# A change to a kernel

A Trainium2 kernel in Tile. Each change is traced through the code before it is run; then its result is given, and at the end why.

## The inputs

From the reference program:

~~~python
kernel_name = 'mk_decoder_postln_d1_seqx_r8_9e42a9'
~~~

The reference program's inputs, by name, type and shape:

~~~text
x: float32 [8, 128, 512]
ctx_4096: float32 [8, 128, 512]
L0_attn_scales_q: float32 [4, 4096]
L0_attn_scales_k: float32 [4, 1024]
L0_attn_scales_v: float32 [4, 1024]
L0_attn_scales_o: float32 [32, 512]
L0_attn_qw_q: int32 [512, 4096]
L0_attn_qw_k: int32 [512, 1024]
L0_attn_qw_v: int32 [512, 1024]
L0_attn_qw_o: int32 [4096, 512]
L0_xattn_Wq: float32 [512, 512]
L0_xattn_bq: float32 [512]
L0_xattn_Wk: float32 [512, 512]
L0_xattn_bk: float32 [512]
L0_xattn_Wv: float32 [512, 512]
L0_xattn_bv: float32 [512]
L0_ffn_weight: float32 [512, 512]
L0_ffn_lora_A: float32 [8, 512, 16]
L0_ffn_lora_B: float32 [8, 16, 512]
L0_ffn_gw1: float32 [32, 512]
L0_ffn_gb1: float32 [32]
L0_ffn_ln_gamma: float32 [32]
L0_ffn_ln_beta: float32 [32]
L0_ffn_gw2: float32 [8, 32]
L0_ffn_gb2: float32 [8]
~~~

## The kernel

This version passes the check below. Parts that the changes do not touch are left out, as marked.

~~~python
import math
from contextlib import ExitStack
import concourse.bass as bass
import concourse.tile as tile
from concourse import mybir
from concourse.bass import ts
from concourse.masks import make_causal_mask, make_identity
from concourse._compat import with_exitstack
F32 = mybir.dt.float32
F32R = mybir.dt.float32r
BF16 = mybir.dt.bfloat16
I32 = mybir.dt.int32
AF = mybir.ActivationFunctionType
ALU = mybir.AluOpType
AX = mybir.AxisListType
PSUM = bass.MemoryType.PSUM
P = 128
B, S, D = 8, 128, 512
N = B * S
KT = D // P
NH, NKV, HD = 32, 8, 128
REP = NH // NKV
COLS = (REP + 2) * HD
ZERO = 8.0
XH, XD = 16, 32
NE, R, TOPK = 8, 16, 2
GH = 4 * NE
FW = D + NE * R + GH
CAPACITY = int(3.0 * N / NE)
ALPHA = 1.0 / R
EPS = 1e-5
NEG = -1e30
HALF = 4
HN = HALF * S
LOAD = 10
OTHERS = {mybir.EngineType.DVE, mybir.EngineType.Activation, mybir.EngineType.Pool}
ORDERED = OTHERS | {mybir.EngineType.PE}
LEAD = 2
PROBS_AT = (24, 28)
AHEAD = 12
O_AT = (11, 13, 23, 25)
W_AT = (16, 17, 18, 23)
X_AT = (14, 15, 16, 17)
RAMP = 11
XL_ON = 'gvgv'
VALUES_FIRST = 12
VALUES_AT = (3, 3, 3, 3, 3, 3, 2)
SCORE_BANKS = ('sc', 'tr', 'av', 'po', 'proj', 'proj')
EARLY_AT = 8
POPS = 2
LATE_GROUPS = (4, 4)
SUM_ORDER = (0, 1, 2)
DIRECT = (6,)
FACTORS_AT = (1, 2)
WEIGH0_ON = 'vvgg'
WEIGH1_ON = 'vvgg'
LADD_AT = 4
GSUM_ON = 'g'
AV_SEQ = 'LENAXJfBWWfKffPWWGHhh'
GATES = ((0, 4, 'tr'), (4, 2, 'sc'), (6, 1, 'po'), (7, 1, 'tr'))
GATE_IN = 5
LATE_SOFT = 6
EVACUATE = (5, 6, 7)
EVACUATE_ON = 'a'
LAST = (0, 1, 3, 4, 5, 2, 6, 7)
AGAIN = ((0, 'av'), (1, 'po'))
END_SEQ = 'ffffffXfffkeNElffPwwfffgofGhTTffOTTffcfhCrrttussWFtFftUtFFDFDFDFDFDDDD'
TURNS = (1, 1, 2, 2, 2)
LOW_ON = 'vggg'
SOFT_ON = 'v'
EARLY_TURNS = ((0, 0, 3, 'av'), (0, 3, 3, 'po'), (1, 0, 3, 'av'), (1, 3, 3, 'po'))
APPLY_ON = 'ppppppav'
WEIGH_ON = 'vvgg'
FIRST_WEIGHED = (2, 0, 3, 1)
SEQUENCE = 'TppApOVpOpOp'
WINDOW = (8, 7, 6, 3)
D_PL = 2
D_CL = 3
D_EXP = 3
D_NORM = 6
D_COS = 4
D_SIN = 10
D_Q = 10
D_ACC = 0
D_STAT = 3
D_POW = 3
D_APPLY = 8
D_W = 6
D_OH = 3
D_OL = 6
D_VT = 6
S_PL = 3
S_CL = 5
S_EXP = 3
S_NORM = 7
S_COS = 3
S_SIN = 10
S_Q = 10
S_ACC = 0
S_W = 6
S_OH = 3
S_OL = 8
S_VT = 6
S_LOAD = 11
STARTING = 1
DELAYS = {
# ... lines 107 to 120 left out
FC = 'vvvvvvvvvv'
FQ = 'vgggvggggv'
FS = 'gvvvvvvvvv'
FO = 'gggg'
# ... lines 125 to 127 left out
FIRST_ON = {"cos": FC, "q": FQ, "sin": FS, "ol": FO}
THEN_ON = {"cos": "v", "q": "g", "sin": "g", "ol": "g"}
BANKS = {"proj": 4, "sc": 1, "tr": 1, "av": 1, "po": 1}
def f32(ap):
    return ap.bitcast(F32)
@with_exitstack
def decoder_kernel(ctx: ExitStack, tc: tile.TileContext, a: dict, out: bass.AP):
    nc = tc.nc
    const = ctx.enter_context(tc.tile_pool(name="const", bufs=1))
    stat = ctx.enter_context(tc.tile_pool(name="stat", bufs=4))
    banks = ctx.enter_context(tc.tile_pool(name="banks", bufs=1, space=PSUM))
    def bank(tag, name, shape=(P, 512)):
        return banks.tile(
            list(shape), F32, tag=tag, name=name, bufs=BANKS[tag]
        )
    def pool(name, side="left", bufs=1):
        cm = tc.tile_pool(name=name, bufs=bufs, side=side)
        return cm, cm.__enter__()
    def close(cm):
        cm.__exit__(None, None, None)
    ident = const.tile([P, P], F32, name="ident")
    make_identity(nc, ident)
    acc = const.tile([P, B, D], F32, name="acc")
    first = stat.tile([P, 1], F32, tag="first", name="first", bufs=1)
    causal = const.tile([P, P], BF16, name="causal")
    tables = const.tile([P, 4, S], F32, name="tables")
    cos_t = {m: tables[:, i, :] for i, m in enumerate("kq")}
    sin_t = {m: tables[:, 2 + i, :] for i, m in enumerate("kq")}
    scales = const.tile([P, NKV, REP + 2, KT], F32, name="scales")
    minus_half = const.tile([P, 1], F32, name="minus_half")
# ... lines 158 to 161 left out
    nc.scalar.activation(first[:], minus_half[:], AF.Exp)
    def split(hi, lo, src, lo_engine=None):
        nc.scalar.copy(hi, src)
        (lo_engine or nc.vector).tensor_tensor(lo, src, f32(hi), ALU.subtract)
    def split2(hi, lo, src, n=1):
        nc.scalar.copy(hi, src)
        later(n, lambda: nc.vector.tensor_tensor(lo, src, f32(hi), ALU.subtract))
    def statistics(x, name, wait=0, aggregations=None):
        st = stat.tile([P, 6], F32, tag="bn", name=f"bn_{name}")
        nc.vector.bn_stats(st[:], x)
        mv = stat.tile([P, 2], F32, tag="mv", name=f"mv_{name}")
# ... lines 173 to 176 left out
        rstd = stat.tile([P, 1], F32, tag="rstd", name=f"rstd_{name}")
        def power():
            nc.gpsimd.tensor_scalar(rstd[:], mv[:, 1:2], EPS, None, ALU.add)
            nc.gpsimd.tensor_tensor(rstd[:], rstd[:], minus_half[:], ALU.pow)
# ... lines 181 to 185 left out
    def normalised(x, name):
        st = stat.tile([P, 6], F32, tag="bn", name=f"bn_{name}")
        nc.vector.bn_stats(st[:], x)
        mv = stat.tile([P, 2], F32, tag="mv", name=f"mv_{name}")
        nc.vector.bn_aggr(mv[:], st[:])
        rstd = stat.tile([P, 1], F32, tag="rstd", name=f"rstd_{name}")
        nc.vector.tensor_scalar(rstd[:], mv[:, 1:2], EPS, None, ALU.add)
        nc.gpsimd.tensor_tensor(rstd[:], rstd[:], minus_half[:], ALU.pow)
        nmr = stat.tile([P, 1], F32, tag="nmr", name=f"nmr_{name}")
        nc.gpsimd.tensor_scalar(nmr[:], mv[:, 0:1], rstd[:], -1.0, ALU.mult, ALU.mult)
        return lambda: nc.scalar.activation(x, x, AF.Identity, scale=rstd[:], bias=nmr[:])
    def layernorm(dst, t, tag, wait=0):
        mv, rstd = statistics(acc[:, t, :], f"{tag}{t}", wait)
        return lambda: nc.vector.tensor_scalar(dst, acc[:, t, :], mv[:, 0:1], rstd[:], ALU.subtract, ALU.mult)
    delayed, slot, starting, instance = [], [0], [True], {}
    def later(n, f, projects=False):
        if slot[0] == 0 or n == 0:
            return f()
        delayed.append((slot[0] + n, f, projects))
    def delay(name):
        return DELAYS[name][0 if starting[0] else 1]
    def engine(name):
        n = instance[name] = instance.get(name, -1) + 1
        first = FIRST_ON[name]
        return nc.vector if (first[n] if n < len(first) else THEN_ON[name]) == "v" else nc.gpsimd
    def tick():
        slot[0] += 1
        due = sorted((d for d in delayed if d[0] <= slot[0]), key=lambda d: d[0])
        delayed[:] = [d for d in delayed if d[0] > slot[0]]
        for d in due:
            d[1]()
    def flush(of=(False, True)):
        while any(d[2] in of for d in delayed):
            d = min((d for d in delayed if d[2] in of), key=lambda d: d[0])
            delayed.remove(d)
            d[1]()
# ... lines 222 to 224 left out
    xh = xp.tile([P, KT, N], F32R, name="xh")
    xl = xp.tile([P, KT, N], F32R, name="xl")
    def load_qkv(g, w, kt):
        raw = proj.tile([P, COLS], I32, tag="raw", name=f"raw{g}_{kt}", bufs=3)
        nc.sync.dma_start(raw[:], a["qkv"][g, kt])
        for i in range(2):
            c = ts(i, COLS // 2)
            later(delay("load") + delay("w") * i, lambda c=c: nc.scalar.activation(w[:, kt, c], raw[:, c], AF.Copy, bias=-ZERO), True)
    def load_o(g, woh, wol, i):
        raw = proj.tile([P, D], I32, tag="oraw", name=f"oraw{g}_{i}", bufs=2)
        sc = proj.tile([P, D], F32, tag="osc", name=f"osc{g}_{i}", bufs=2)
        nc.sync.dma_start(raw[:], a["qw_o"][ts(g * REP + i, P), :])
        nc.sync.dma_start(sc[:], a["scales_o"][g * REP + i, :].partition_broadcast(P))
        w = proj.tile([P, D], F32, tag="ow", name=f"ow{g}_{i}", bufs=2)
        hi, lo = woh[:, i, :], wol[:, i, :]
        later(delay("load"), lambda: nc.vector.scalar_tensor_tensor(w[:], raw[:], ZERO, sc[:], ALU.subtract, ALU.mult), True)
        later(delay("load") + delay("oh"), lambda: nc.scalar.copy(hi, w[:]), True)
        later(delay("load") + delay("ol"), lambda: engine("ol").tensor_tensor(lo, w[:], f32(hi), ALU.subtract), True)
    def projection(g, hf, w, j, dst, then=None):
        n = f"{g}_{hf}_{j}"
        parts = []
        def whole(kt):
            if kt == 0:
                parts.append(bank("proj", f"ps{n}"))
            for i, (y, x) in enumerate(((w[:, kt, ts(j, HD)], xh), (w0_low(j)[:, kt, :], xh), (w[:, kt, ts(j, HD)], xl))):
                nc.tensor.matmul(
                    parts[0][:], y, x[:, kt, ts(hf, HN)], start=(kt == 0 and i == 0), stop=(kt == KT - 1 and i == 2)
                )
            if kt == KT - 1:
                nc.scalar.copy(dst, parts[0][:])
                if then:
                    then()
        if g == 0:
            return [lambda kt=kt: whole(kt) for kt in range(KT)]
        def group(kt):
# ... lines 260 to 265 left out
            if kt == 0:
                p = proj.tile([P, HN], F32, tag="part", name=f"part{n}", bufs=4)
# ... lines 268 to 275 left out
    def table(x):
        return x.unsqueeze(1).to_broadcast([P, HALF, S])
    def seqs(x):
        return x.rearrange("p (b s) -> p b s", b=HALF)
    def roped(g, hf, w, j, dst, m):
        n = f"{g}_{hf}_{j}"
        h = HD // 2
        x = proj.tile([P, HN], F32, tag="x", name=f"x{n}", bufs=3)
        def rope():
            sw = proj.tile([P, HN], F32, tag="sw", name=f"sw{n}", bufs=3)
            nc.sync.dma_start(sw[0:h], x[h:P])
            nc.sync.dma_start(sw[h:P], x[0:h])
            t = proj.tile([P, HN], F32, tag="t", name=f"t{n}", bufs=2)
            later(delay("cos"), lambda: engine("cos").tensor_tensor(seqs(t[:]), seqs(x[:]), table(cos_t[m]), ALU.mult), True)
            later(delay("sin"), lambda: engine("sin").tensor_tensor(seqs(sw[:]), seqs(sw[:]), table(sin_t[m]), ALU.mult), True)
            later(delay("q"), lambda: engine("q").tensor_tensor(dst, t[:], sw[:], ALU.add), True)
        return projection(g, hf, w, j, x[:], rope)
    def values(g, hf, w, vh, vl):
        n = f"{g}_{hf}"
        x = proj.tile([P, HN], F32, tag="x", name=f"xv{n}", bufs=3)
        def turn():
            tr = bank("tr", f"trv{n}", (P, HALF, HD))
            for t in range(HALF):
                nc.tensor.transpose(tr[:, t, :], x[:, ts(t, S)], ident[:])
            split2(vh[:], vl[:], tr[:])
        return projection(g, hf, w, REP + 1, x[:], lambda: later(delay("vt"), turn, True))
    def projections(g, hf, w, wo):
        n = f"{g}_{hf}"
        q = att.tile([P, REP, HN], F32, tag="q", name=f"q{n}", bufs=2)
        k = att.tile([P, HN], F32, tag="k", name=f"k{n}", bufs=2)
        vh = att.tile([P, HALF, HD], F32R, tag="vh", name=f"vh{n}", bufs=2)
        vl = att.tile([P, HALF, HD], F32R, tag="vl", name=f"vl{n}", bufs=2)
        units = roped(g, hf, w, REP, k[:], "k")
        for r in (REP - 1, *range(REP - 1)):
            units += roped(g, hf, w, r, q[:, r, :], "q")
        units += values(g, hf, w, vh, vl)
        return {"q": q, "k": k, "vh": vh, "vl": vl, "wo": wo}, units
    def attention_probs(g, b, t):
        j, n = b % HALF, f"{g}_{b}"
        sc = bank("sc", f"sc{n}", (P, REP, S))
        for r in range(REP):
            nc.tensor.matmul(sc[:, r, :], t["q"][:, r, ts(j, S)], t["k"][:, ts(j, S)], start=True, stop=True)
        nmx = stat.tile([P, REP], F32, tag="nmx", name=f"nmx{n}")
        p = att.tile([P, REP, S], F32, tag="p", name=f"p{n}", bufs=LEAD + 1)
# ... lines 320 to 324 left out
        den = stat.tile([P, REP], F32, tag="den", name=f"den{n}")
        rden = stat.tile([P, REP], F32, tag="rden", name=f"rden{n}")
        def exponentials():
            for r in range(REP):
                nc.scalar.activation(
                    p[:, r, :], p[:, r, :], AF.Exp, scale=-1.0, bias=nmx[:, r : r + 1],
                    accum_out=den[:, r : r + 1],
                )
        def normalise():
            nc.vector.reciprocal(rden[:], den[:])
            nc.gpsimd.tensor_tensor(p[:], p[:], rden[:].unsqueeze(2).to_broadcast([P, REP, S]), ALU.mult)
# ... lines 336 to 338 left out
    def attention_turn(g, b, p):
        n = f"{g}_{b}"
        tr = bank("tr", f"tr{n}", (P, REP, S))
        for r in range(REP):
            nc.tensor.transpose(tr[:, r, :], p[:, r, :], ident[:])
        ph = att.tile([P, REP, S], F32R, tag="ph", name=f"ph{n}", bufs=2)
        pl = att.tile([P, REP, S], F32R, tag="pl", name=f"pl{n}", bufs=2)
        split2(ph[:], pl[:], tr[:], delay("pl"))
        return ph, pl
    def attention_values(g, b, t, ph, pl):
        j, n = b % HALF, f"{g}_{b}"
        av = bank("av", f"av{n}", (P, REP, S))
        terms = ((t["vh"], ph), (t["vl"], ph), (t["vh"], pl))
        for i, (v, pt) in enumerate(terms):
            nc.tensor.matmul(av[:], v[:, j, :], pt[:], start=(i == 0), stop=(i == 2))
        ch = att.tile([P, REP, S], F32R, tag="ch", name=f"ch{n}", bufs=2)
        cl = att.tile([P, REP, S], F32R, tag="cl", name=f"cl{n}", bufs=2)
        split2(ch[:], cl[:], av[:], delay("cl"))
        return ch, cl
    def attention_out(g, b, t, ch, cl):
        woh, wol = t["wo"]
        po = []
# ... lines 361 to 371 left out
                    def normalise():
                        later(D_APPLY, layernorm(acc[:, b, :], b, "a", D_POW))
                    later(n, normalise)
        return [lambda i=i, c=c, w=w: part(i, c, w) for i, (c, w) in enumerate(((ch, woh), (ch, wol), (cl, woh)))]
    def new_qkv(g):
        return proj.tile([P, KT, COLS], F32R, tag="w", name=f"w{g}", bufs=2)
    def new_o(g):
        return tuple(att.tile([P, REP, D], F32R, tag=f"wo{m}", name=f"wo{m}{g}", bufs=2) for m in "hl")
    w, wo = new_qkv(0), new_o(0)
    wraw = proj.tile([P, KT, COLS], I32, tag="w", name="wraw", bufs=2)
    xraw = [
        att.tile([P, KT, HN], F32, tag=tag, name=f"xraw{hf}", bufs=2) for hf, tag in enumerate(("q", "woh"))
# ... lines 384 to 386 left out
    def load_x(hf, k):
        nc.sync.dma_start(xraw[hf][:, ts(k, 2), :], xview[:, ts(k, 2), ts(hf, HN)])
    def split_x(hf, kt):
        split(xh[:, kt, ts(hf, HN)], xl[:, kt, ts(hf, HN)], xraw[hf][:, kt, :], nc.gpsimd if (XL0_ON, XL_ON)[hf][kt] == "g" else None)
    w0_q = att.tile([P, REP, D], F32R, tag="wol", name="w0_q", bufs=2)
    w0_kv = proj.tile([P, KT, 2 * HD], F32R, name="w0_kv")
    def w0_low(j):
        return w0_q[:, :, ts(j, HD)] if j < REP else w0_kv[:, :, ts(j - REP, HD)]
    PIECES = [(slice(2 * i, 2 * i + 2), REP - 1, 2) for i in range(2)]
# ... lines 396 to 400 left out
    def load_w0(n):
        kts, j, m = PIECES[n]
        c = slice(j * HD, (j + m) * HD)
        nc.sync.dma_start(wraw[:, kts, c], wview[0][:, kts, c])
    def piece(x, n):
        return x.rearrange("p (k c) -> p k c", c=PIECES[n][2] * HD)
    def spread(n, tag):
        ps = bank(tag, f"spread{n}")[:, : sizes[n]]
        nc.tensor.matmul(ps, one_row, spread_w0[:1, starts[n] : starts[n + 1]], start=True, stop=True)
        return piece(ps, n)
    def load_spread(n0, n1):
        c = slice(starts[n0], starts[n1])
        nc.sync.dma_start(spread_w0[:, c], a["scales_first"][0, c].partition_broadcast(P))
    def scale_w0(n, scs):
        kts, j, m = PIECES[n]
        c = slice(j * HD, (j + m) * HD)
        x = piece(proj.tile([P, HN], F32, tag="part", name=f"scaled{n}", bufs=4)[:, : sizes[n]], n)
# ... lines 418 to 434 left out
    causal32 = proj.tile([P, P], F32, tag="x", name="causal32", bufs=3)
    make_causal_mask(nc, causal32, NEG)
    nc.vector.tensor_copy(causal[:], causal32[:])
    gw2 = const.tile([GH + 1, NE], F32, name="gw2")
    xb = {m: const.tile([P, KT], F32, name=f"xb{m}") for m in "kq"}
    rows = {"gb1": const.tile([P, GH], F32, name="row_gb1")}
    columns = {m: const.tile([GH, 1], F32, name=f"column_{m}") for m in ("gamma", "beta")}
    def load_small():
        nc.sync.dma_start(gw2[:], a["gw2T"])
        for m in "kq":
            nc.sync.dma_start(xb[m][:], a[f"b{m}T"])
        for m in columns:
            nc.sync.dma_start(columns[m][:], a[m])
        nc.sync.dma_start(rows["gb1"][:], a["gb1"].partition_broadcast(P))
    late, values_late = [], []
    xk = {"w": {}}
    def stage(m, tag):
        raw = xk["raw" + m] = att.tile([P, KT, D], F32, tag=tag, name=f"xwraw{m}", bufs=2)
        nc.sync.dma_start(raw[:], a[f"W{m}T"].rearrange("(k p) n -> p k n", p=P))
    def weights(m, work, n):
        w = xk["w"][m] = {p: work.tile([P, KT, D], F32R, tag=f"xw{m}{p}", name=f"xw{m}{p}") for p in "hl"}
        for kt in range(KT):
            c = w["h"][:, kt, :], w["l"][:, kt, :], xk["raw" + m][:, kt, :], nc.gpsimd
            later(n + 4 * kt, lambda c=c: split(*c))
    def open_keys():
        close(xp_cm)
        xk["wcm"], work = pool("xwk")
        weights("k", work, 2)
        raw = xk["ctx0"] = att.tile([P, KT, HN], F32, tag="q", name="ctxraw0", bufs=2)
        nc.sync.dma_start(raw[:], a["ctxT"].rearrange("(k p) n -> p k n", p=P)[:, :, ts(0, HN)])
    def open_cross():
        close(proj_cm)
        xk["kvcm"], kv = pool("xkv", "right")
        xk["kT"] = [kv.tile([P, KT, HN], F32, tag=f"kT{hf}", name=f"xkT{hf}") for hf in range(1)]
        raw = xk["ctx1"] = kv.tile([P, KT, HN], F32, tag="kT1", name="ctxraw1")
        nc.sync.dma_start(raw[:], a["ctxT"].rearrange("(k p) n -> p k n", p=P)[:, :, ts(1, HN)])
        bv_raw = att.tile([P, HN], F32, tag="k", name="bv_raw", bufs=2)[:2, :]
        nc.sync.dma_start(bv_raw, a["bv"].partition_broadcast(2))
        bias = kv.tile([2, D], F32R, name="bv_rows")
        both = kv.tile([2, P], F32R, name="both_rows")
        xk["cm"], work = pool("xwork", "right")
        c = xk["c"] = {
            m: [work.tile([P, HALF, KT, S], F32R, tag=f"c{m}{hf}", name=f"ctx{m}{hf}") for hf in range(2)] for m in "hl"
        }
        w = xk["w"]
        def bias_rows():
            nc.scalar.activation(both[:], ident[:2, :], AF.Copy, bias=1.0, scale=0.0)
            nc.scalar.copy(bias[:], bv_raw)
            nc.vector.tensor_tensor(bv_raw, bv_raw, f32(bias[:]), ALU.subtract)
            nc.vector.tensor_scalar(bias[:], f32(bias[:]), ident[:2, 0:1], None, ALU.mult)
            nc.vector.scalar_tensor_tensor(bias[:], bv_raw, ident[:2, 1:2], f32(bias[:]), ALU.mult, ALU.add)
        def context(hf, n):
            for kt in range(KT):
                x = (
                    c["h"][hf][:, :, kt, :],
                    c["l"][hf][:, :, kt, :],
                    seqs(xk[f"ctx{hf}"][:, kt, :]),
                    nc.gpsimd if kt % 2 else nc.vector,
                )
                later(n + 3 * kt, lambda x=x: split(*x))
        def keys(hf, o):
            half_c = {m: x[hf].rearrange("p b k s -> p k b s") for m, x in c.items()}
            def dst():
                if len(xk["kT"]) == hf:
                    xk["kT"].append(kv.tile([P, KT, HN], F32, tag=f"kT{hf}", name=f"xkT{hf}"))
                return xk["kT"][hf][:, o, :]
            return x_projection(dst, "k", w["k"], half_c, hf, o)
# ... lines 502 to 504 left out
            def part(kt):
                if kt == 0:
                    bk.append(bank("proj", f"pxv{t}"))
                for i, (x, y) in enumerate((("h", "h"), ("h", "l"), ("l", "h"))):
                    nc.tensor.matmul(
                        bk[0][:], c[x][hf][:, j, kt, :], w["v"][y][:, kt, :], start=(kt == 0 and i == 0), stop=False
                    )
                if kt == KT - 1:
                    nc.tensor.matmul(bk[0][:], both[:], bias[:], start=False, stop=True)
                    nc.scalar.copy(values_of(t), bk[0][:])
# ... lines 515 to 525 left out
    def values_of(t):
        hf, j = divmod(t, HALF)
        if len(xk["v"]) == hf:
            pl, tag = ((xk["kv"], "v"), (xk["work"], "ch0"))[hf]
            xk["v"].append(pl.tile([P, HALF, D], F32, tag=tag, name=f"xv{hf}"))
        return xk["v"][hf][:, j, :]
# ... lines 532 to 549 left out
    def half(h):
        g, hf = divmod(h, 2)
        if g not in o_w:
            o_w[g] = new_o(g)
        return projections(g, hf, qkv_w[g], o_w[g])
    ctx.enter_context(tc.manual_schedule(engines=ORDERED))
    slot[0] = 1
# ... lines 557 to 595 left out
    def at(s):
        g, b = divmod(s, B)
        return g, b, halves[s // HALF]
# ... lines 599 to 636 left out
        slots = SEQUENCE.count("p")
        done = 0
        for i, what in enumerate(SEQUENCE):
# ... lines 640 to 664 left out
    x1 = [
        {m: p.tile([P, KT, HN], F32R, tag=f"x1{m}", name=f"x1{m}{hf}") for m in "hl"}
        for hf, p in enumerate((e2, xq))
    ]
    qT = xq.tile([P, KT, N], F32, name="xqT")
    wq = {m: xq.tile([P, KT, D], F32R, name=f"xwq{m}") for m in "hl"}
    def load_wq(kt):
        raw = xr.tile([P, D], F32, tag="raw", name=f"xwraw{kt}", bufs=2)
        nc.sync.dma_start(raw[:], a["WqT"][ts(kt, P), :])
        return lambda: split(wq["h"][:, kt, :], wq["l"][:, kt, :], raw[:], nc.gpsimd)
    turn_n = [0]
    def other_bank(name, shape=(P, 512)):
        turn_n[0] += 1
        return bank(("sc", "tr", "av", "po")[turn_n[0] % 4], name, shape)
    def transposed(tr, t):
        for kt in range(KT):
            nc.tensor.transpose(tr[:, kt, :], acc[:, t, ts(kt, P)], ident[:])
        return tr
# ... lines 683 to 692 left out
        tr = transposed(other_bank(f"tr_x1{t}", (P, KT, S)), t)
# ... lines 694 to 698 left out
    def chunk(hf, m, rg):
        return (hf * KT + m) * 4 + rg
    def scores_of(c):
        k = c // 4
        if k not in quads:
            memory = {4: (e2, "x1h"), 5: (e2, "x1l"), 6: (xk["work"], "cl0"), 7: (xk["work"], "cl1")}
            if k in memory:
                pl, tag = memory[k]
                quads[k] = pl.tile([P, 4, HALF, S], F32, tag=tag, name=f"E{k}")
            else:
                quads[k] = ep.tile([P, 4, HALF, S], F32, tag=f"E{k}", name=f"E{k}")
        return quads[k][:, c % 4]
    xscale = 1.0 / math.sqrt(XD)
    LATE = len(LATE_GROUPS)
    EARLY = (2 * XH - sum(LATE_GROUPS)) // 4
    GROUPS = EARLY + LATE
    SIZES = (4,) * EARLY + LATE_GROUPS
    FIRST = [sum(SIZES[:i]) for i in range(GROUPS + 1)]
    gmax = ep.tile([P, EARLY, S], F32, name="gmax")
    gsum = ep.tile([P, EARLY, S], F32, name="gsum")
    lmax = ep.tile([P, 1 + LATE, S], F32, name="lmax")
    mx = ep.tile([P, S], F32, name="xmx")
    tops, lsum, sums, added, order, at_end = {}, [], {}, {}, list(SUM_ORDER), []
    def group_of(c):
        return next(i for i in range(GROUPS) if c < FIRST[i + 1])
    def max_of(gi):
        return gmax[:, gi, :] if gi < EARLY else lmax[:, gi - EARLY + 1, :]
    def late_sum(k, terms, n):
        sums.setdefault(k, (n, []))[1].extend(terms)
    def add_up():
        while order and order[0] in sums:
# ... lines 730 to 740 left out
    def across(x, n=HALF):
        return x.unsqueeze(1).to_broadcast([P, n, S])
    def by_token(x):
        return x.rearrange("p m s -> p s m")
# ... lines 745 to 759 left out
    def cross_scores(hf, m, rg):
        c = chunk(hf, m, rg)
        gi = group_of(c)
        i = c - FIRST[gi]
        if rg == 0:
            cross_products(hf, m)
        if i == 0:
            tops[gi] = xq.tile([P, HALF, S], F32, tag="top", name=f"top{gi}", bufs=1)
            nc.scalar.copy(tops[gi][:], burst[c][:])
        else:
            nc.vector.tensor_tensor(tops[gi][:], tops[gi][:], burst[c][:], ALU.max)
    def close_group(gi):
# ... lines 772 to 774 left out
        part = None if direct else ep.tile([P, HALF, S], F32, tag="part", name=f"part{gi}", bufs=1)
        e = [scores_of(c0 + i) for i in range(n)]
        def minus(i):
            nc.vector.tensor_tensor(e[i], burst.pop(c0 + i)[:], across(max_of(gi)), ALU.subtract)
        def exponential(i):
            nc.scalar.activation(e[i], e[i], AF.Exp, scale=xscale)
        def add(i):
            if direct:
                late_sum(gi - EARLY + 1, [e[i][:, j, :] for j in range(HALF)], n * HALF)
            elif i:
                (nc.gpsimd if early else nc.vector).tensor_tensor(
                    part[:], e[0] if i == 1 else part[:], e[i], ALU.add
                )
        def total():
            if early:
                nc.gpsimd.tensor_tensor(part[:, :2, :], part[:, :2, :], part[:, 2:, :], ALU.add)
                nc.gpsimd.tensor_tensor(gsum[:, gi, :], part[:, 0, :], part[:, 1, :], ALU.add)
            else:
                late_sum(gi - EARLY + 1, [part[:, j, :] for j in range(HALF)], HALF)
# ... lines 794 to 797 left out
        at = max(soft[1], soft[2])
        for i in range(n):
            if i >= 2:
                soon(at, lambda i=i: exponential(i))
            soon(at + (max(i, 1) if early else 1), lambda i=i: add(i))
        soon(at + (n - 1 if early else 1), total if not direct else lambda: None)
        if last:
            at_end.insert(
# ... lines 806 to 810 left out
            soon(
                at + LADD_AT,
                lambda: nc.vector.tensor_tensor(gmax[:], gmax[:], across(lmax[:, 0, :], EARLY), ALU.mult),
            )
        soft[2] = at
# ... lines 816 to 818 left out
    def early_factors():
        return [
            lambda: nc.vector.tensor_tensor(gmax[:], gmax[:], across(lmax[:, 0, :], EARLY), ALU.subtract),
            lambda: nc.scalar.activation(gmax[:], gmax[:], AF.Exp, scale=xscale),
            lambda: (nc.gpsimd if GSUM_ON == "g" else nc.vector).tensor_tensor(gsum[:], gsum[:], gmax[:], ALU.mult),
            lambda: late_sum(0, [gsum[:, i, :] for i in range(EARLY)], EARLY),
        ]
    soft = [{}, 0, 0]
    def soon(n, f):
        soft[0].setdefault(n, []).append(f)
    def soften():
        for f in soft[0].pop(soft[1], ()):
            f()
        soft[1] += 1
    def scored(hf, m, rg):
# ... lines 834 to 838 left out
        if c + 1 == FIRST[gi + 1]:
            if SIZES[gi] > 1:
                nc.vector.tensor_reduce(max_of(gi), by_token(tops[gi][:]), AX.X, ALU.max)
            if gi == GROUPS - 1:
                soft[2] = soft[1]
# ... lines 844 to 870 left out
    close(xq_cm)
    fw_cm, fwp = pool("fw", "right")
    fw = xk["work"].tile([P, KT, D], F32, tag="xwvh", name="fw")
    fg = fwp.tile([P, KT, FW - D], F32, name="fg")
    lb = fwp.tile([P, D], F32, name="lb")
# ... lines 876 to 879 left out
    for kt in range(KT):
        diagonal = fw[:, kt, ts(kt, P)]
        nc.gpsimd.tensor_tensor(diagonal, diagonal, ident[:], ALU.add)
    total = ep.tile([P, HALF, S], F32, tag="part", name="total", bufs=1)[:, : 1 + LATE, :]
    nc.vector.tensor_tensor(total, lsum[0][:], lmax[:], ALU.mult)
    nc.vector.tensor_reduce(mx[:], by_token(total), AX.X, ALU.add)
    nc.vector.reciprocal(mx[:], mx[:])
    def early_inverse(x, y):
        nc.vector.tensor_tensor(gmax[:, x:y, :], gmax[:, x:y, :], across(mx[:], y - x), ALU.mult)
    def weigh(b, m, engine):
        hf, j = divmod(b, HALF)
        c, end = chunk(hf, m, 0), chunk(hf, m, 0) + 4
        while c < end:
            gi = group_of(c)
            n = min(end, FIRST[gi + 1]) - c
            e = quads[c // 4][:, c % 4 : c % 4 + n, j, :]
            engine.tensor_tensor(e, e, across(max_of(gi), n), ALU.mult)
            c += n
    def turn_x2(t):
        tr = transposed(bank("tr", f"tr_x2{t}", (P, KT, S)), t)
        x2f[t] = fp.tile([P, KT, S], F32, tag="x2f", name=f"x2f{t}", bufs=3)
        nc.scalar.copy(x2f[t][:], tr[:])
    def gate_in(t):
        ps = bank("av", f"pg{t}", (P, FW - D))
        for kt in range(KT):
            nc.tensor.matmul(ps[:], x2f[t][:, kt, :], fg[:, kt, :], start=(kt == 0), stop=(kt == KT - 1))
        nc.scalar.copy(tmp[:, t, :], ps[:, :P])
        ht = h[:, t, :]
        nc.vector.tensor_tensor(ht, ps[:, P:], rows["gb1"][:], ALU.add)
        return normalised(ht, f"g{t}")
    outp = {}
    def main_product(t, tag):
        def part(kt):
            if t not in outp:
                outp[t] = bank(tag, f"pf{t}")
            nc.tensor.matmul(
                outp[t][:], x2f[t][:, kt, :], fw[:, kt, :], start=(kt == 0), stop=False, skip_group_check=True
            )
        return [lambda kt=kt: part(kt) for kt in range(KT)]
    def gate_turn(t, n, tag):
        tr = bank(tag, f"trh{t}", (P, 4, S))
        for j in range(n):
            nc.tensor.transpose(tr[:GH, j, :], h[:, t + j, :], ident[:])
        nc.scalar.activation(
            hT[:GH, t : t + n, :], tr[:GH, :n, :], AF.Relu, scale=columns["gamma"][:], bias=columns["beta"][:]
        )
    def gate_out(t, n, tag):
        pg = bank(tag, f"pgate{t}", (P, n, NE))
        for j in range(n):
            nc.tensor.matmul(pg[:, j, :], hT[:, t + j, :], gw2[:], start=True, stop=True)
        return pg
    def gate_top(t, n, pg):
        first = fp.tile([P, n], F32, name=f"gfirst{t}")
        second = fp.tile([P, n, NE], F32, name=f"second{t}")
        def each(x):
            return x.unsqueeze(2).to_broadcast([P, n, NE])
        def choose(k):
            gates = second[:] if k else pg[:]
            oh, largest = onehot[:, k, t : t + n, :], top[:, k, t : t + n]
            nc.vector.tensor_reduce(largest, gates, AX.X, ALU.max)
            if n == 1:
                nc.vector.scalar_tensor_tensor(oh[:, 0], gates[:, 0], largest, rank[:], ALU.is_equal, ALU.mult)
            else:
                nc.vector.tensor_tensor(oh, gates, each(largest), ALU.is_equal)
                nc.vector.tensor_tensor(oh, oh, rank[:].unsqueeze(1).to_broadcast([P, n, NE]), ALU.mult)
            nc.vector.tensor_reduce(first[:], oh, AX.X, ALU.max)
            nc.vector.tensor_tensor(oh, oh, each(first[:]), ALU.is_equal)
            if k == 0:
                nc.vector.scalar_tensor_tensor(second[:], oh, -3e38, gates, ALU.mult, ALU.add)
        def place():
            gates, before = rank_tiles[0][:, 0], rank_tiles[1]
            nc.vector.tensor_copy(gates, pg[:, 0, :])
            of, other = (gates.unsqueeze(i).to_broadcast([P, NE, NE]) for i in (2, 1))
            nc.vector.tensor_tensor(before[:, :, 0, :], other, of, ALU.is_gt)
            nc.vector.tensor_tensor(before[:, :, 1, :], other, of, ALU.is_ge)
            nc.vector.tensor_tensor(before[:], before[:], rank_tiles[2][:], ALU.mult)
            nc.vector.tensor_reduce(first[:], before[:].rearrange("p e a f -> p e (a f)"), AX.X, ALU.add)
            nc.vector.tensor_tensor(
                onehot[:, :, t, :], first[:].unsqueeze(1).to_broadcast([P, TOPK, NE]), rank_tiles[3][:], ALU.is_equal
            )
        def values():
            both = second[:]
            (nc.gpsimd if SOFT_ON == "g" else nc.vector).tensor_tensor(
                both, onehot[:, :, t, :], rank_tiles[0][:, 0].unsqueeze(1).to_broadcast([P, TOPK, NE]), ALU.mult
            )
            nc.vector.tensor_reduce(top[:, :, t], both, AX.X, ALU.add)
        if n == 1:
            first = fp.tile([P, NE], F32, name=f"place{t}")
            second = fp.tile([P, TOPK, NE], F32, name=f"both{t}")
            rank_tiles = [fp.tile([P, 1, NE], F32, name=f"gates{t}"), fp.tile([P, NE, 2, NE], F32, name=f"before{t}"), *orders]
            return [place, values]
        return [lambda: choose(0), lambda: choose(1)]
    def gate_softmax(t, n):
        p0, p1 = (pr[:, k, t : t + n] for k in range(TOPK))
        engine = nc.gpsimd if t and SOFT_ON == "g" else nc.vector
        def start():
            engine.tensor_tensor(p0, top[:, 1, t : t + n], top[:, 0, t : t + n], ALU.subtract)
            nc.scalar.activation(p1, p0, AF.Exp)
        def end():
            if t == 0:
                nc.vector.tensor_reduce(
                    earlier[:], onehot[:, :, :n, :].rearrange("p k t e -> p k e t"), AX.X, ALU.add
                )
            engine.tensor_scalar(p0, p1, 1.0, None, ALU.add)
            if engine is nc.vector:
                nc.vector.reciprocal(p0, p0)
            else:
                nc.gpsimd.tensor_tensor(p0, p0, minus_one[:].to_broadcast([P, n]), ALU.pow)
            engine.tensor_tensor(p1, p1, p0, ALU.mult)
            for k in range(TOPK):
                engine.tensor_tensor(
                    chosen[:, k, t : t + n, :],
                    onehot[:, k, t : t + n, :],
                    pr[:, k, t : t + n].unsqueeze(2).to_broadcast([P, n, NE]),
                    ALU.mult,
                )
        return [start, end]
    def engine_of(m, on=WEIGH_ON):
        return nc.vector if on[m] == "v" else nc.gpsimd
# ... lines 999 to 1001 left out
    early_inverse(KT, EARLY)
    nc.vector.tensor_tensor(lmax[:, 1:, :], lmax[:, 1:, :], across(mx[:], LATE), ALU.mult)
    for m in range(KT):
        weigh(1, m, engine_of(m, WEIGH1_ON))
    def open_ffn():
        nonlocal fp, tmp, h, hT, onehot, chosen, top, pr, rank, ones, orders, experts, earlier, minus_one
        cm, fp = pool("f")
        shared = xk["work"].tile([P, 2, B, S], F32, tag="ch1", name="tmp_hT")
        tmp = shared[:, 0]
        h = fp.tile([P, B, GH], F32, name="h")
        hT = shared[: GH + 1, 1]
        onehot = fp.tile([P, TOPK, B, NE], F32, name="onehot")
        chosen = fp.tile([P, TOPK, B, NE], F32, name="chosen")
        top = fp.tile([P, TOPK, B], F32, name="top")
        pr = fp.tile([P, TOPK, B], F32, name="pr")
        rank = fp.tile([P, NE], F32, name="rank")
        ones = fp.tile([P, P], F32, name="ones")
        orders = [
            fp.tile([P, NE, 2, NE], F32, name="order"),
            fp.tile([P, TOPK, NE], F32, name="places"),
        ]
        earlier = fp.tile([P, TOPK, NE], F32, name="earlier")
        minus_one = fp.tile([P, 1], F32, name="minus_one")
        experts = fp.tile([P, TOPK, NE], F32, name="experts")
        return cm
    fp = tmp = h = hT = onehot = chosen = top = pr = rank = ones = orders = experts = earlier = minus_one = f_cm = None
    x2f, apply, norm, fill, avs, pg = {}, {}, {}, [], {}, {}
    def cross_values(i):
        av = bank("sc", f"xav{i}", (P, KT, S))
        hf, j = divmod(i, HALF)
        for k in range(XH):
            m, g = divmod(k, 4)
            nc.tensor.matmul(
                av[ts(g, XD), m, :],
                values_of(i)[:, ts(k, XD)],
                scores_of(chunk(hf, m, g))[:, j, :],
                start=True,
                stop=True,
                tile_position=(0, g * XD),
            )
        avs[i] = fwp.tile([P, KT, S], F32, tag="raw", name=f"avs{i}", bufs=KT)
        nc.scalar.copy(avs[i][:], av[:])
    def cross_residual(i):
        tr = bank("po", f"tr_av{i}", (P, KT, S))
        for m in range(KT):
            nc.tensor.transpose(tr[:, m, :], avs[i][:, m, :], ident[:])
        res = acc[:, i, :].rearrange("p (d h) -> p d h", h=XH)
        nc.vector.tensor_tensor(
            res, res, tr[:].rearrange("p m (g d) -> p d m g", g=4).rearrange("p d m g -> p d (m g)"), ALU.add
        )
        apply[i] = normalised(acc[:, i, :], f"x{i}")
    def evacuate(t):
        if EVACUATE_ON == "a":
            nc.scalar.copy(acc[:, t, :], outp.pop(t)[:])
        else:
            nc.vector.tensor_copy(acc[:, t, :], outp.pop(t)[:])
    def gate(k, what):
        t, n, tag = GATES[k]
        if what == "G":
            gate_turn(t, n, tag)
        elif what == "H":
            pg[k] = gate_top(t, n, gate_out(t, n, tag))
        else:
            pg[k].pop(0)()
    def step(what, i, state):
        if what == "L" and i - 1 in apply:
            apply.pop(i - 1)()
        elif what == "W" and i + 2 < B:
            m = state["w"] = state.get("w", -1) + 1
            weigh(i + 2, m, engine_of(m))
        elif what == "A" and i < B:
            cross_values(i)
        elif what == "B" and i < B:
            cross_residual(i)
        elif what == "X" and i:
            turn_x2(i - 1)
        elif what == "P" and i:
            norm[i - 1] = gate_in(i - 1)
        elif what == "N" and norm:
            norm.pop(min(norm))()
        elif what in "GHh" and i == GATE_IN:
            gate(0, what)
        elif what in "JK" and i == B - 1:
            gate(1, "GH"["JK".index(what)])
        elif what == "E" and i in EVACUATE:
            evacuate(EVACUATE.index(i))
        elif what == "f" and fill:
            fill.pop(0)()
    for i in range(B):
        if i == 0:
            f_cm = open_ffn()
        if i == GATE_IN - 1:
            for e in range(NE):
                nc.gpsimd.memset(rank[:, e : e + 1], float(NE - e))
            nc.gpsimd.memset(ones[:], 1.0)
            nc.gpsimd.memset(minus_one[:], -1.0)
            for k in range(TOPK):
                nc.gpsimd.memset(orders[1][:, k, :], float(k))
            nc.vector.tensor_reduce(
                experts[:, 0], ident[:].rearrange("p (e r) -> p e r", r=R), AX.X, ALU.add
            )
            nc.gpsimd.tensor_scalar(experts[:, 1], experts[:, 0], ALPHA, None, ALU.mult)
            nc.gpsimd.tensor_copy(experts[:, 0], experts[:, 1])
            of, other = (rank[:].unsqueeze(i).to_broadcast([P, NE, NE]) for i in (2, 1))
            nc.vector.tensor_tensor(orders[0][:, :, 0, :], other, of, ALU.is_lt)
            nc.vector.tensor_tensor(orders[0][:, :, 1, :], other, of, ALU.is_gt)
            nc.gpsimd.memset(hT[GH : GH + 1], 1.0)
        state = {}
        for what in AV_SEQ:
            step(what, i, state)
        while fill:
# ... lines 1113 to 1115 left out
    lows = ep.tile([P, TOPK, B, S], F32, tag="E0", name="low")
    pair = ep.tile([P, TOPK, B, S], F32, tag="E1", name="pair")
    chosen_low, allowed_low = (pair[:, i] for i in range(2))
    allowed = fp.tile([P, TOPK], F32, name="allowed")
    counts = []
    def count():
        if not counts:
            gate(3, "h")
            counts.append(bank("tr", "pcount", (P, TOPK, NE)))
            nc.tensor.matmul(counts[0][:], ones[:], earlier[:], start=True, stop=False)
            for t in range(LATE_SOFT, B - 1):
                nc.tensor.matmul(counts[0][:], ones[:], onehot[:, :, t, :], start=False, stop=False)
            return
        pc, t = counts[0], B - 1
        nc.tensor.matmul(pc[:], ones[:], onehot[:, :, t, :], start=False, stop=True)
        own = fp.tile([P, TOPK, NE], F32, name="own")
        nc.vector.scalar_tensor_tensor(own[:], pc[:], float(CAPACITY), experts[:], ALU.is_le, ALU.mult)
        nc.vector.tensor_reduce(allowed[:], own[:], AX.X, ALU.add)
    def low_rank(k, t, n):
        x = tmp[:, t : t + n, :].rearrange("p t (e r) -> p t e r", r=R)
        y = (chosen_low, tmp)[k][:, t : t + n, :].rearrange("p t (e r) -> p t e r", r=R)
        (nc.gpsimd if LOW_ON[2 * (t > 0) + k] == "g" else nc.vector).tensor_tensor(
            y, x, chosen[:, k, t : t + n, :].unsqueeze(3).to_broadcast([P, n, NE, R]), ALU.mult
        )
    def turn_early(k, n, size, tag):
        tr = bank(tag, f"trt{k}_{n}", (P, 4, S))
        x = (chosen_low, tmp)[k]
        for i in range(size):
            nc.tensor.transpose(tr[:, i, :], x[:, LAST[n + i], :], ident[:])
        nc.scalar.copy(lows[:, k, n : n + size, :], tr[:, :size, :])
    late_turn, chosen_k = [], [0, 1]
    def turn_late(tag):
        n = B - LATE_SOFT
        tr = bank(tag, "trt_late", (P, TOPK, n, S))
        for i in range(n):
            for k in range(TOPK):
                nc.tensor.transpose(tr[:, k, i, :], (chosen_low, tmp)[k][:, LAST[LATE_SOFT + i], :], ident[:])
        late_turn.append(tr)
    def combine(n, size):
        if n < LATE_SOFT:
            x, y = (lows[:, k, n : n + size, :] for k in range(TOPK))
        else:
            x, y = (late_turn[0][:, k, n - LATE_SOFT : n - LATE_SOFT + size, :] for k in range(TOPK))
        to = lows[:, 0, n : n + size, :]
        nc.scalar.activation(to, x, AF.Identity, scale=allowed[:, 0:1])
        nc.vector.scalar_tensor_tensor(allowed_low[:, n : n + size, :], y, allowed[:, 1:2], to, ALU.mult, ALU.add)
    def again(t, tag):
        outp[t] = bank(tag, f"pa{t}")
        nc.tensor.matmul(outp[t][:], ident[:], acc[:, t, :], start=True, stop=False, skip_group_check=True)
    def finish(n):
        t = LAST[n]
# ... lines 1167 to 1170 left out
        if not whole:
            y = acc[:, t, :]
            nc.vector.tensor_tensor(y, y, ps[:], ALU.add)
        mine = []
        mv, rstd = statistics(y, f"f{t}", aggregations=mine)
        while aggregations:
            aggregations.pop(0)()
        if n % 3 == 0:
            o = fp.tile([P, D], F32, tag="x2f", name=f"o{t}", bufs=3)
        else:
            o = fwp.tile([P, D], F32, tag="raw", name=f"o{t}", bufs=KT)
        nmr = stat.tile([P, 1], F32, tag="nmr", name=f"nmr{t}")
        if APPLY_ON[n] == "p":
            mine.append(lambda: nc.gpsimd.tensor_scalar(nmr[:], mv[:, 0:1], rstd[:], -1.0, ALU.mult, ALU.mult))
        aggregations.extend(mine)
        def apply():
            if APPLY_ON[n] == "v":
                nc.vector.tensor_scalar(o[:], y, mv[:, 0:1], rstd[:], ALU.subtract, ALU.mult)
            else:
                if APPLY_ON[n] == "a":
                    nc.vector.tensor_scalar(nmr[:], mv[:, 0:1], rstd[:], -1.0, ALU.mult, ALU.mult)
                nc.scalar.activation(o[:], y, AF.Identity, scale=rstd[:], bias=nmr[:])
            nc.sync.dma_start(out[t], o[:])
# ... lines 1194 to 1198 left out
    ends, before, aggregations = list(range(B)), [], []
    for what in END_SEQ:
# ... lines 1201 to 1220 left out
        elif what in "go":
# ... lines 1222 to 1224 left out
        elif what in "eE":
# ... lines 1226 to 1228 left out
        elif what in "cC":
# ... lines 1230 to 1246 left out
        elif what in "FQ":
# ... lines 1248 to 1264 left out
def kernel(**inputs):
# ... lines 1266 to 1269 left out
    def flatT(x):
        return x.reshape(-1, x.shape[-1]).T
# ... lines 1272 to 1278 left out
    def by_head(x, heads):
        x = x.reshape(-1, P, NKV, heads * HD)
        return x.transpose(2, 0, 1, 3)
    def scales_by_head(x, heads):
        return x.reshape(KT, NKV, heads, HD).transpose(3, 1, 2, 0)
    def first_scales():
        q, k, v = (i[f"L0_attn_scales_{m}"][:, : n * HD] for m, n in (("q", REP), ("k", 1), ("v", 1)))
        early = np.concatenate([q[:, (REP - 1) * HD :], k], axis=1)
        return np.concatenate([x.reshape(-1) for x in (early, q[:, : (REP - 1) * HD], v)])[None]
# ... lines 1288 to 1323 left out
    for name, x in laid_out.items():
        x = np.ascontiguousarray(x)
        arrays[f"in_{name}"] = x
        args[name] = nc.dram_tensor(f"in_{name}", x.shape, mybir.dt.from_np(x.dtype), kind="ExternalInput").ap()
    out = nc.dram_tensor("out", (B, S, D), F32, kind="ExternalOutput").ap()
# ... lines 1329 to 1333 left out
~~~

## The check

Each version is built for the chip and then run in the instruction-level simulator with its race detector on. The run must end, and the outputs must be finite and agree with the reference within bounds. A version can fail by a data race, a semaphore race, a deadlock, NaN or inf, wrong values, a read of memory that it has not written, or a refusal by the build. The simulator fills memory that was never written with NaN and refuses most reads of bytes that still belong to an earlier tile. Tile gives a tile its slot at its first write; tiles of one tag take their slots in the order in which the code first writes them, while other ready work may be reordered; a deadlock over slots is found when the kernel is built. The race detector takes semaphore waits and drains, with what follows from them, as order. Queue order serves between TensorE's matmuls and transposes, except in the row-tile case below; on another engine it does not order a compute instruction's write after an earlier compute instruction's read, whatever the distance. It also counts as data races, when nothing orders them, two engines on one PSUM bank and 32-partition quadrant, reads included; two matmuls from different row tiles of one tiling mode into one bank and quadrant; and two Pool instructions in which different Q7 cores both read or both write the same 16 partitions, the cores being counted from each operand's start partition. A wait on an engine's compute instruction covers its earlier compute instructions. Most reads of SBUF or PSUM bytes last written under another tensor's name are refused, padding included.

## Change 1, to the kernel above

~~~diff
--- before.py
+++ after.py
@@ -56,8 +56,8 @@
 WEIGH1_ON = 'vvgg'
 LADD_AT = 4
 GSUM_ON = 'g'
-AV_SEQ = 'LENAXJfBWWfKffPWWGHhh'
-GATES = ((0, 4, 'tr'), (4, 2, 'sc'), (6, 1, 'po'), (7, 1, 'tr'))
+AV_SEQ = 'LAHXfNEJBWWGffKfPWWhh'
+GATES = ((0, 4, 'av'), (4, 2, 'sc'), (6, 1, 'po'), (7, 1, 'tr'))
 GATE_IN = 5
 LATE_SOFT = 6
 EVACUATE = (5, 6, 7)
@@ -880,6 +880,46 @@
     for kt in range(KT):
         diagonal = fw[:, kt, ts(kt, P)]
         nc.gpsimd.tensor_tensor(diagonal, diagonal, ident[:], ALU.add)
+    fp = tmp = h = hT = onehot = chosen = top = pr = rank = ones = orders = experts = earlier = minus_one = f_cm = None
+    def open_ffn():
+        nonlocal fp, tmp, h, hT, onehot, chosen, top, pr, rank, ones, orders, experts, earlier, minus_one
+        cm, fp = pool("f")
+        shared = xk["work"].tile([P, 2, B, S], F32, tag="ch1", name="tmp_hT")
+        tmp = shared[:, 0]
+        h = fp.tile([P, B, GH], F32, name="h")
+        hT = shared[: GH + 1, 1]
+        onehot = fp.tile([P, TOPK, B, NE], F32, name="onehot")
+        chosen = fp.tile([P, TOPK, B, NE], F32, name="chosen")
+        top = fp.tile([P, TOPK, B], F32, name="top")
+        pr = fp.tile([P, TOPK, B], F32, name="pr")
+        rank = fp.tile([P, NE], F32, name="rank")
+        ones = fp.tile([P, P], F32, name="ones")
+        orders = [
+            fp.tile([P, NE, 2, NE], F32, name="order"),
+            fp.tile([P, TOPK, NE], F32, name="places"),
+        ]
+        earlier = fp.tile([P, TOPK, NE], F32, name="earlier")
+        minus_one = fp.tile([P, 1], F32, name="minus_one")
+        experts = fp.tile([P, TOPK, NE], F32, name="experts")
+        return cm
+    def gate_constants():
+        for e in range(NE):
+            nc.gpsimd.memset(rank[:, e : e + 1], float(NE - e))
+        nc.gpsimd.memset(ones[:], 1.0)
+        nc.gpsimd.memset(minus_one[:], -1.0)
+        for k in range(TOPK):
+            nc.gpsimd.memset(orders[1][:, k, :], float(k))
+        nc.vector.tensor_reduce(
+            experts[:, 0], ident[:].rearrange("p (e r) -> p e r", r=R), AX.X, ALU.add
+        )
+        nc.gpsimd.tensor_scalar(experts[:, 1], experts[:, 0], ALPHA, None, ALU.mult)
+        nc.gpsimd.tensor_copy(experts[:, 0], experts[:, 1])
+        of, other = (rank[:].unsqueeze(i).to_broadcast([P, NE, NE]) for i in (2, 1))
+        nc.vector.tensor_tensor(orders[0][:, :, 0, :], other, of, ALU.is_lt)
+        nc.vector.tensor_tensor(orders[0][:, :, 1, :], other, of, ALU.is_gt)
+        nc.gpsimd.memset(hT[GH : GH + 1], 1.0)
+    f_cm = open_ffn()
+    gate_constants()
     total = ep.tile([P, HALF, S], F32, tag="part", name="total", bufs=1)[:, : 1 + LATE, :]
     nc.vector.tensor_tensor(total, lsum[0][:], lmax[:], ALU.mult)
     nc.vector.tensor_reduce(mx[:], by_token(total), AX.X, ALU.add)
@@ -1003,28 +1043,6 @@
     nc.vector.tensor_tensor(lmax[:, 1:, :], lmax[:, 1:, :], across(mx[:], LATE), ALU.mult)
     for m in range(KT):
         weigh(1, m, engine_of(m, WEIGH1_ON))
-    def open_ffn():
-        nonlocal fp, tmp, h, hT, onehot, chosen, top, pr, rank, ones, orders, experts, earlier, minus_one
-        cm, fp = pool("f")
-        shared = xk["work"].tile([P, 2, B, S], F32, tag="ch1", name="tmp_hT")
-        tmp = shared[:, 0]
-        h = fp.tile([P, B, GH], F32, name="h")
-        hT = shared[: GH + 1, 1]
-        onehot = fp.tile([P, TOPK, B, NE], F32, name="onehot")
-        chosen = fp.tile([P, TOPK, B, NE], F32, name="chosen")
-        top = fp.tile([P, TOPK, B], F32, name="top")
-        pr = fp.tile([P, TOPK, B], F32, name="pr")
-        rank = fp.tile([P, NE], F32, name="rank")
-        ones = fp.tile([P, P], F32, name="ones")
-        orders = [
-            fp.tile([P, NE, 2, NE], F32, name="order"),
-            fp.tile([P, TOPK, NE], F32, name="places"),
-        ]
-        earlier = fp.tile([P, TOPK, NE], F32, name="earlier")
-        minus_one = fp.tile([P, 1], F32, name="minus_one")
-        experts = fp.tile([P, TOPK, NE], F32, name="experts")
-        return cm
-    fp = tmp = h = hT = onehot = chosen = top = pr = rank = ones = orders = experts = earlier = minus_one = f_cm = None
     x2f, apply, norm, fill, avs, pg = {}, {}, {}, [], {}, {}
     def cross_values(i):
         av = bank("sc", f"xav{i}", (P, KT, S))
@@ -1079,7 +1097,7 @@
             norm[i - 1] = gate_in(i - 1)
         elif what == "N" and norm:
             norm.pop(min(norm))()
-        elif what in "GHh" and i == GATE_IN:
+        elif (what == "G" and i == GATE_IN) or (what in "Hh" and i == GATE_IN + 1):
             gate(0, what)
         elif what in "JK" and i == B - 1:
             gate(1, "GH"["JK".index(what)])
@@ -1088,24 +1106,6 @@
         elif what == "f" and fill:
             fill.pop(0)()
     for i in range(B):
-        if i == 0:
-            f_cm = open_ffn()
-        if i == GATE_IN - 1:
-            for e in range(NE):
-                nc.gpsimd.memset(rank[:, e : e + 1], float(NE - e))
-            nc.gpsimd.memset(ones[:], 1.0)
-            nc.gpsimd.memset(minus_one[:], -1.0)
-            for k in range(TOPK):
-                nc.gpsimd.memset(orders[1][:, k, :], float(k))
-            nc.vector.tensor_reduce(
-                experts[:, 0], ident[:].rearrange("p (e r) -> p e r", r=R), AX.X, ALU.add
-            )
-            nc.gpsimd.tensor_scalar(experts[:, 1], experts[:, 0], ALPHA, None, ALU.mult)
-            nc.gpsimd.tensor_copy(experts[:, 0], experts[:, 1])
-            of, other = (rank[:].unsqueeze(i).to_broadcast([P, NE, NE]) for i in (2, 1))
-            nc.vector.tensor_tensor(orders[0][:, :, 0, :], other, of, ALU.is_lt)
-            nc.vector.tensor_tensor(orders[0][:, :, 1, :], other, of, ALU.is_gt)
-            nc.gpsimd.memset(hT[GH : GH + 1], 1.0)
         state = {}
         for what in AV_SEQ:
             step(what, i, state)
~~~

### Trace

1. The hunks, in order.
 - Constants: `AV_SEQ` becomes `'LAHXfNEJBWWGffKfPWWhh'`, and `GATES[0]` becomes `(0, 4, 'av')`. This moves gate 0's transposes and logits from PSUM tag `tr` to tag `av`.
 - `fp = tmp = ... = None`, `open_ffn` and a new `gate_constants` go before `total`, and both functions are called there. They touch pool `f`, tag `ch1` of `xk["work"]`, and `rank`, `ones`, `minus_one`, `orders`, `experts`, and row `hT[GH : GH + 1]`.
 - The old `open_ffn` and `None` line after `weigh(1, ...)` go.
 - `step`: `G` still runs at `i == 5`, while `H` and `h` run at `i == 6`.
 - The AV loop loses `open_ffn` at 0 and the constants at 4.

2. Names. `open_ffn` uses `nonlocal` on names that the moved `None` line binds in the enclosing function, and `f_cm = open_ffn()` follows. Nothing printed resets them afterwards, since the old `None` line is deleted. In `gate_constants` the `i` is the generator's own. `weigh` and `early_inverse` do not use `fp`. This closes.

3. Pool space and position. Pool `f` holds the same tiles as before. Printed pools open around it: `fw_cm` on the right, earlier than both positions, and `xq_cm` closed before both. Lines 999 to 1001 are left out and are not relied on. Nothing in the printed lines between the two positions opens or closes a pool, so the total does not grow.

4. `ch1`. `tmp_hT` takes the slot of `c["h"][1]` or its like, the context tile `ch1`. The earliest write is now `nc.gpsimd.memset(hT[GH : GH + 1], 1.0)`, at partition 32, before `total`. Could an old reader of `ch1` come later in the code? `ch1` is read by `x_projection` and the value projection parts, whose calls come before `close(xq_cm)` as far as printed; the AV phase reads `values_of`, which lives in `v` and `ch0`. The slot is waited for through the old tile's release. Row 32 is written once and `gate_turn` writes only `hT[:GH, ...]`, so the row survives until `gate_out`.

5. Constants' operands. `rank` is written by eight Pool memsets, then read by DVE as `other`/`of`; Tile adds the waits. `experts[:, 0]` is reduced by DVE from `ident`, read by Pool into `experts[:, 1]`, then copied back. The order of the code is unchanged within the block. Each operand is SBUF, so Pool is allowed. Pool does not touch PSUM here.

6. Data of gate 0. `gate_in(t)` runs at `P` of `i = t + 1`, and its normalisation at `N` of the next trip. At `i = 5`, `N` comes before `G` and pops `norm[3]`, so `h[:, 0..3]` are normalised before `gate_turn(0, 4, 'av')`. At `i = 7`, `N` pops `norm[5]` before `J` transposes tokens 4 and 5. No missing value there.

7. `G` at `i = 5`. `trh0` is `bank('av', ...)`, and `BANKS` gives `av` one buffer. The previous `av` tile is `pg3`, read by the copy to `tmp` and the add into `ht` at trip 4. `trh0`'s reader is the Relu activation inside `gate_turn` itself. Next, `P` of trip 5 allocates `pg4` in `av`, after that activation. Chain: `pg3` release, `trh0`, Relu, `pg4`. Each step runs forwards.

8. Trip `i = 6`, letter by letter: `L`, `A` (`xav6` in `sc`), `H`, `X` (`tr_x25` in `tr`), `f`, `N` (`norm[4]`), `E`, `B` (`po`), `W W` idle because `i + 2 < B` is false, `f f`, `f`, `P`, `h`, `h`.
 - `H`: `pg[k] = gate_top(t, n, gate_out(t, n, tag))`. `gate_out` makes `pgate0 = bank('av', ...)` and writes it with four matmuls. It waits for `pg4`'s readers of trip 5, which are already issued.
 - For `n == 4`, `gate_top` only returns `[lambda: choose(0), lambda: choose(1)]`; no read of `pgate0` has been written yet.
 - `P`: `gate_in(5)` makes `pg5 = bank("av", ...)`, the next tile of the same one-buffer tag, and writes it with matmuls.
 - first `h`: `choose(0)` has `gates = second[:] if k else pg[:]`, so `nc.vector.tensor_reduce(largest, gates, ...)`, `is_equal` and the `scalar_tensor_tensor` into `second` all read `pgate0`.

9. Question: can `pg5` get its slot before `choose(0)`? A tile's release depends on all its accessors, so `pgate0` is released only once `choose(0)`'s DVE reads are done. The first `pg5` matmul must wait for them. On DVE, `gate_in(5)` writes `nc.vector.tensor_tensor(ht, ps[:, P:], ...)` before `choose(0)`, and `ht` needs the completed `pg5` matmuls. The cycle is: `pg5` matmul waits for `choose(0)`; `choose(0)` stands behind the `ht` add on DVE; the `ht` add waits for the `pg5` matmul.

10. Could DVE take `choose(0)` first? It has no data dependence on `gate_in(5)`: its other operands are `top`, `onehot`, `rank`, `first`, `second`. Only the order of issue closes the cycle. `ctx.enter_context(tc.manual_schedule(engines=ORDERED))` stands ahead of this section, and `ORDERED` is `OTHERS` with PE, where `OTHERS` contains DVE. So DVE keeps the code's order, and the Trainium skill's PSUM page says that VectorE's queue is strict FIFO. The cycle is therefore not broken by reordering.

11. Does an equal hold exist in the old order? There `G H h h` followed `P W W` and used `tr`; the `tr` readers `choose(0)` came before the next trip's `turn_x2`. That order has no intervening allocation of the tag, so the hazard is new.

12. Remaining places. Gate 1 at `i = 7`: `A` makes `xav7` in `sc`, then `J` takes `sc` after `avs[7]` is copied, and `K` takes it after the Relu; no later `A` follows within the loop. `E` now follows the first `f` of a trip. If that `f` needs a `proj` bank held by an `outp`, PE waits for the ACT copy of `evacuate`, which needs only finished products and earlier ACT work. The fill lines 1113 to 1115 are left out; nothing printed closes a cycle there.

13. Weighing. The moved constants and pool hold up. The `av` slot cycle of steps 8 to 10 is certain in the written order, and slot cycles are found at build, ahead of any simulated access. Forecast: the build reports a deadlock, at `pg5` waiting for the slot of `pgate0`.

Verdict before the run: it deadlocks (chance of passing: 4 in 100).

### Result

The version deadlocked.

~~~text
DeadlockException: Deadlock detected!
Tile pg5_7652 (needed by I-7653, InstMatmult from kernel.py::945) is waiting for a slot of tag 'av' of pool 'banks' (bufs=1); all of that tag's slots are held by pgate0_7616.
If the tiles on a line above must be live at the same time, raise bufs= for their tag or give some of them another tag.
  line 1329, in kernel: with tile.TileContext(nc) as tc:
~~~

## Trying a fix

Steps 8 to 10 found this fault: the message's `pg5_7652`, needed by matmul I-7653, waits for `pgate0_7616`, which holds the only slot of `av`. The repair puts `choose(0)`, the last reader of `pgate0`, before `P` of trip 6.

~~~diff
--- before.py
+++ after.py
@@ -57,5 +57,5 @@
 LADD_AT = 4
 GSUM_ON = 'g'
-AV_SEQ = 'LAHXfNEJBWWGffKfPWWhh'
+AV_SEQ = 'LAHXfNEJBWWGffKfhPWWh'
 GATES = ((0, 4, 'av'), (4, 2, 'sc'), (6, 1, 'po'), (7, 1, 'tr'))
 GATE_IN = 5
~~~

At trip 6 the first `h` now puts `choose(0)` ahead of the `ht` add on DVE, and its inputs need only PE work written before `P`. `pgate0` is then released and `pg5` can start. `choose(1)` reads `second`, not PSUM, so it may stay last. The risk left is a second fault hidden behind this one, in the moved `E`, the early constants or the left-out fill lines; the printed orders show none, so a pass is likely. Chance of passing: 84 in 100.

The patched version passed the check.

The run confirms that the build now finds a slot for each tile and that the simulated outputs pass; the patched version was not run on a chip. The patch cures the fault. It gives up one detail of the change, the late place of `choose(0)`, which DVE now takes before `gate_in(5)`'s add. Tag `av`, `H` near the start of trip 6 and the early constants stay. No other printed place needs the same mend.

## Why change 1 failed

A tile in a one-buffer tag is released by all its accessors, deferred lambdas included, so its last reader must not stand, on an ordered engine, behind work that needs the tag's next tile. The rule comes from slot release together with the written order of PE and DVE. Before the change, gate 0 used `'tr'` with `G`, `H`, `h`, `h` consecutive in trip 5, so no `tr` tile fell between `H` and the reads.

On a chip. The build stops while the instructions are being ordered, so no program exists and nothing reaches a chip.

The trace in hindsight. Steps 8 to 10 decided it and hold. Step 10 rested on the unprinted behaviour of `manual_schedule`; the message fits its reading without stating the DVE half of the cycle. Step 3 left lines 999 to 1001 unread and step 12 left the fill lines unread. The patched version keeps the moved constants, the early `ch1` write and the new place of `E`, so its pass settles them together, for the simulator.

To carry over. When a gate's PSUM tile moves to a one-buffer tag and its readers are deferred lambdas, walk the step string for any other tile of that tag first written between the producer's step and the last reader's step, and check that the last reader does not stand, on an ordered engine, behind work that needs that other tile.
